# A change to a kernel

A Trainium2 kernel in raw Bass. Each change is traced through the code before it is run; then its result is given, and at the end why.

## The inputs

From the reference program:

~~~python
kernel_name = 'mk_prb_d1_jaxref_r4_f01439'
_drawn_inputs = setup_inputs
def setup_inputs(seed: int=0):
    np.random.seed(seed)
    _w = jnp.asarray
    def _L0_attn_setup():
        import jax, jax.numpy as jnp
        import numpy as np
        D_MODEL = 256
        NUM_HEADS = 16
        D_K = D_MODEL // NUM_HEADS
        ROPE_THETA = 10000.0
        def _apply_rope(t):
            S, dk = (t.shape[-2], t.shape[-1])
            inv_freq = 1.0 / ROPE_THETA ** (jnp.arange(0, dk, 2) / dk)
            angles = jnp.outer(jnp.arange(S), inv_freq)
            cos = jnp.repeat(jnp.cos(angles), 2, axis=-1).astype(t.dtype)
            sin = jnp.repeat(jnp.sin(angles), 2, axis=-1).astype(t.dtype)
            t_even = t[..., 0::2]
            t_odd = t[..., 1::2]
            t_rot = jnp.stack([-t_odd, t_even], axis=-1).reshape(t.shape)
            return t * cos + t_rot * sin
        key = jax.random.key(seed)
        kx, kq, kk, kv, ko = jax.random.split(key, 5)
        B, S = (4, 512)
        std = (2.0 / (D_MODEL + D_MODEL)) ** 0.5
        def w(k):
            return jax.random.truncated_normal(k, -3.0, 3.0, (D_MODEL, D_MODEL), jnp.float32) * std
        return {'x': jax.random.normal(kx, (B, S, D_MODEL), jnp.float32), 'Wq': w(kq), 'Wk': w(kk), 'Wv': w(kv), 'Wo': w(ko)}
    _L0_attn_in = _L0_attn_setup()
    def _L0_ffn_setup():
        import jax, jax.numpy as jnp
        import numpy as np
        B, S, H, E = (2, 512, 256, 16)
        key = jax.random.key(seed)
        k0, k1, k2, k3 = jax.random.split(key, 4)
        tokens = jax.random.normal(k0, (B, S, H), dtype=jnp.float32)
        gate_w = jax.random.normal(k1, (E, H), dtype=jnp.float32) * H ** (-0.5)
        expert_w = jax.random.normal(k2, (E, H, H), dtype=jnp.float32) * H ** (-0.5)
        expert_b = jax.random.normal(k3, (E, H), dtype=jnp.float32) * 0.01
        return {'tokens': tokens, 'gate_w': gate_w, 'expert_w': expert_w, 'expert_b': expert_b}
    _L0_ffn_in = _L0_ffn_setup()
    _d = {'L0_attn_x': _L0_attn_in['x'], 'L0_attn_Wq': _L0_attn_in['Wq'], 'L0_attn_Wk': _L0_attn_in['Wk'], 'L0_attn_Wv': _L0_attn_in['Wv'], 'L0_attn_Wo': _L0_attn_in['Wo'], 'L0_ffn_gate_w': _L0_ffn_in['gate_w'], 'L0_ffn_expert_w': _L0_ffn_in['expert_w'], 'L0_ffn_expert_b': _L0_ffn_in['expert_b']}
    _x0 = _d['L0_attn_x']
    _d['L0_attn_x'] = jax.random.normal(jax.random.fold_in(jax.random.key(seed), 1), (8, 1024, 256), dtype=_x0.dtype)
    del _x0
    return _d
def setup_inputs(seed=0):
    import zlib
    import numpy as np
    out = dict(_drawn_inputs(seed))
    spreads = {}
    factors = {'L0_ffn_expert_b': 26.919}
    for name, (base, spread) in spreads.items():
        noise = np.random.default_rng([zlib.crc32(name.encode()), seed]).standard_normal(out[name].shape)
        drawn = base * np.exp(spread * noise) if base else spread * noise
        out[name] = jnp.asarray(drawn.astype(out[name].dtype))
    for name, factor in factors.items():
        out[name] = (out[name] * factor).astype(out[name].dtype)
    return out
~~~

## The kernel

This version passes the check below. Parts that the changes do not touch are left out, as marked.

~~~python
from contextlib import ExitStack
import numpy as np
import concourse.bass as bass
from concourse import mybir
F32 = mybir.dt.float32
BF16 = mybir.dt.bfloat16
I32 = mybir.dt.int32
ALU = mybir.AluOpType
ACT = mybir.ActivationFunctionType
X = mybir.AxisListType.X
ds = bass.ds
P = 128
B, S, D = 8, 1024, 256
H, DK = 16, 16
G = 4
HG = H // G
GD = HG * DK
C = D // P
TB = S // P
T = B * TB
N = B * S
E = 16
MT = 2 * N // P + E
PAIRS = MT // 2
PU = 6
B_MOE, B_COMB = 2, 5
# ... lines 27 to 31 left out
HALF = S // 2
# ... lines 33 to 37 left out
STEPS = [(1, j) for j in range(8)] + [(0, j) for j in range(4)]
NS = len(STEPS)
# ... lines 40 to 43 left out
CREDIT = 2
# ... lines 45 to 52 left out
def first_q(k):
    hf, j = STEPS[k]
    return max(HALF * hf, P * j)
def width(k):
    return HALF * (STEPS[k][0] + 1) - first_q(k)
def is_diag(k):
    hf, j = STEPS[k]
    return j * P >= HALF * hf
def wait(eng, sem, value):
    if isinstance(value, int) and value <= 0:
        return
    eng.wait_ge(sem, value)
def wait_apart(eng, sem, value, tick):
    eng.wait_ge(sem, value)
    eng.sem_inc(tick, 1)
def build(nc, a):
    xnt_d = nc.dram_tensor("xnt_scratch", [B, P, C, S], F32, kind="Internal").ap()
    xn_d = nc.dram_tensor("xn_scratch", [N, D], F32, kind="Internal").ap()
    h_d = nc.dram_tensor("h_scratch", [N, D], F32, kind="Internal").ap()
    y_d = nc.dram_tensor("y_scratch", [MT * P, D], F32, kind="Internal").ap()
    list_d = nc.dram_tensor("list_scratch", [P * MT, 1], I32, kind="Internal").ap()
    part_d = [nc.dram_tensor(f"part_scratch{i}", [3, 2, DK, HG * S], BF16, kind="Internal").ap() for i in range(2)]
    bias_d = nc.dram_tensor("bias_scratch", [3, E, D], BF16, kind="Internal").ap()
    max_d = [nc.dram_tensor(f"max_scratch{i}", [3, HG, TB, P], BF16, kind="Internal").ap() for i in range(2)]
    x_rows = a["x"].rearrange("b s d -> (b s) d")
    out_rows = a["out"].rearrange("b s d -> (b s) d")
    with ExitStack() as ctx:
        def sb(name, shape, dt=F32, to=ctx):
            return to.enter_context(nc.sbuf_tensor(name, shape, dt))
# ... lines 82 to 85 left out
        headsum = sb("headsum", [P, 2 * HG], BF16)
        wv = sb("wv", [P, C, D])
# ... lines 88 to 103 left out
        s_tick = sem("s_tick")
        with ExitStack() as p1:
# ... lines 106 to 167 left out
            with nc.Block() as block:
# ... lines 169 to 219 left out
                def _(dve):
# ... lines 221 to 270 left out
                    src = logits[:, TB:TB + T, :]
                    for s in range(2):
# ... lines 273 to 277 left out
                        if s == 0:
                            then(dve.scalar_tensor_tensor(work[1][:], hot[0][:], BIG, logit, ALU.mult, ALU.add))
                            src = work[1][:]
# ... lines 281 to 347 left out
                def _(act):
# ... lines 349 to 351 left out
                    with act.Fori(0, B // XS) as i:
                        for par in range(XS):
# ... lines 354 to 358 left out
                            for q in range(4):
                                act.wait_ge(s_turn, 4 * n + q + 1)
                                act.activation(xt[par % 2][:].rearrange("p c (t s) -> p t c s", s=P)[:, 2 * q:2 * q + 2],
                                               turn[q][:].rearrange("p (t c) s -> p t c s", c=C), ACT.Copy).then_inc(s_xt, 1)
# ... lines 363 to 365 left out
        xT = sb("xT", [P, C, S])
        rot_a = sb("rot_a", [P, S])
        rot_b = sb("rot_b", [P, S])
        qk = sb("qk", [P, S])
        parts = sb("parts", [P, 3, S], BF16)
# ... lines 371 to 377 stand in the diff
        attn = sb("attn", [P, TB, D])
        attn_t = sb("attn_t", [P, C, S])
        resid = [sb(f"resid{i}", [P, 2, D]) for i in range(2)]
        maxrow = sb("maxrow", [2 * DK, 3, P], BF16)
        nmax = sb("nmax", [P, 1])
# ... lines 383 to 392 left out
        y_m = [sb(f"y_m{i}", [P, 2, D]) for i in range(2)]
        pick_c = pick_m
        y_c = [x_m[0], x_m[1]]
        h_c = [y_m[0][:, 0, :], y_m[1][:, 0, :]]
        last_x = ew[:].rearrange("p e c d -> p (e c) d")[:, 0:TB]
        last_y = ew[:].rearrange("p e c d -> p (e c) d")[:, TB:3 * TB].rearrange("p (t s) d -> p t s d", s=2)
        def ps(name, shape, dt=F32):
            return ctx.enter_context(nc.psum_tensor(name, shape, dt))
        st_ps = [ps(f"st_ps{i}", [P, 2, HALF]) for i in range(2)]
        acc = ps("acc", [P, HALF])
# ... lines 403 to 409 stand in the diff
        s_ = {n: sem("s_" + n) for n in names}
        s_load = [sem(f"s_load{i}") for i in range(2)]
        s_res_in = [sem(f"s_res_in{i}") for i in range(2)]
        s_res_out = [sem(f"s_res_out{i}") for i in range(2)]
        s_xm = [sem(f"s_xm{i}") for i in range(3)]
        s_yst = [sem(f"s_yst{i}") for i in range(2)]
        s_yc = [sem(f"s_yc{i}") for i in range(2)]
        s_last_y = [sem(f"s_last_y{i}") for i in range(len(LAST))]
        s_hc = [sem(f"s_hc{i}") for i in range(2)]
        s_oc = [sem(f"s_oc{i}") for i in range(2)]
        def kind(b):
            return "plain" if b < B_MOE else "moe" if b < B_COMB else "comb"
        def walk(eng, unit, before_comb=None):
            for b in range(B_MOE):
                for g in range(G):
                    unit(b, g, "plain")
            with eng.Fori(B_MOE, B_COMB) as b:
                for g in range(G):
                    unit(b, g, "moe")
            if before_comb:
                before_comb()
            with eng.Fori(B_COMB, B_LAST) as b:
                for g in range(G):
# ... lines 433 to 438 stand in the diff
            return not (isinstance(b, int) and b == 0)
        def has_next(b, g):
            return not (isinstance(b, int) and b == B_LAST and g == G - 1)
        def pair0(b, g):
# ... lines 443 to 445 left out
        def per_unit(b):
            return CU_LAST if isinstance(b, int) and b >= B_LAST else CU
        def tile_c0(b, g):
            return G * CU * (b - B_COMB) + per_unit(b) * g
        def crounds(b, g):
            return G * CU // 2 * (b - B_COMB) + per_unit(b) // 2 * g
        with nc.Block() as block:
            @block.tensor
            def _(pe):
# ... lines 455 to 477 stand in the diff
                    pe.transpose(m0[0:1, 0:P], nmax[:], ident[:]).then_inc(s_["nt_full"], 1)
                def find_max(n, sl, rnd):
                    wait_apart(pe, s_["flagged"], n + 1, s_tick)
                    v = pe.value_load(flag[0:1, 0:1], min_val=0, max_val=1)
                    with pe.If(v > 0):
                        wait_apart(pe, s_load[sl], 16 * (NLOAD * rnd + 6), s_tick)
                        with pe.Fori(0, TB) as i:
                            for w in range(2 * HG):
                                h, half = w // 2, w % 2
                                pe.wait_ge(s_["slow_dve"], CREDIT + SLOW_DVE * n + 2 * (2 * HG * i + w))
# ... lines 488 to 496 left out
                def scores(u, g, k, pr):
                    hf, j = STEPS[k]
                    sl = g % 2
                    wait(pe, s_["exp"], EX * u + 2 * k + pr - 1)
                    for hh in range(2):
                        h = 2 * pr + hh
                        last = pe.matmul(st_ps[pr][:, hh, 0:width(k)], k_op[sl][0:99, h, j * P:(j + 1) * P],
                                         q_op[sl][0:99, h, first_q(k):first_q(k) + width(k)], start=True, stop=not is_diag(k))
# ... lines 505 to 522 stand in the diff
                    bank = m1 if half == 0 else m0
                    wait(pe, s_["o_copied"], 2 * u + half + 1)
                    for t in range(4):
                        last = pe.transpose(bank[:, t * P:(t + 1) * P], o_t[half][:, t * P:(t + 1) * P], ident[:])
# ... lines 527 to 546 left out
                def expert_product(m, p):
# ... lines 548 to 554 left out
                    last.then_inc(s_["mm_full"], 1)
                def unit(b, g, kd):
                    u = G * b + g
                    n, gn = u + 1, (g + 1) % G
                    bn = b + (1 if g == G - 1 else 0)
                    prev, nxt = has_prev(b, g), has_next(b, g)
# ... lines 561 to 567 stand in the diff
                        done["w"] = G * b if has_prev_batch(b) else 0
                    def free(*kinds):
                        take([(kk + "_used", done[kk] + (CREDIT if kk in ("mt", "mm") else 0)) for kk in kinds if not (isinstance(done[kk], int) and done[kk] <= 0)])
                    if moe and g == 0:
                        wait(pe, s_["ew_in"], 16)
                    gap = NS // per_unit(b)
                    for k in range(NS):
                        if k == 0:
# ... lines 576 to 598 stand in the diff
                            out_turn(u - 1, 1)
                            done["o"] += 1
                        if moe and k % 2 == 1:
                            free("mm", "v", "n", "e")
                            expert_product(m + k // 2, k // 2)
                            done["mm"] += 1
                        if tail and k in (4, 5):
                            wait(pe, s_["o_used"], 2 * u)
                            free("qk", "mt", "o", "e")
                            attn_turn(b - 1, 2 * (k - 4), m1)
                            done["e"] += 1
# ... lines 610 to 633 stand in the diff
                            free("qk", "mt", "w")
                            out_turn(u, 0)
# ... lines 636 to 647 stand in the diff
                U = G * B
                values(U - 1, G - 1, NS - 2)
                values(U - 1, G - 1, NS - 1)
                out_turn(U - 1, 1)
                wait(pe, s_["o_used"], 2 * U)
                for i in range(4):
                    wait(pe, s_["e_used"], 4 * (B - 1) + i - 1)
                    attn_turn(B - 1, i, (m1, m2)[i % 2])
                for i in range(4):
                    wait(pe, s_["w_used"], 4 * (B - 1) + i - 1)
                    wait(pe, s_["e_used"], 4 * (B - 1) + i + 1)
                    out_project(B - 1, i, (m0, acc)[i % 2])
            @block.scalar
            def _(act):
                def exps(u, k, pr):
                    wait(act, s_["pv"], NS * u + k - 2)
# ... lines 664 to 673 stand in the diff
                    act.activation(squares[:], qk[:], ACT.Square).then_inc(s_["sq"], 1)
                def copy_o(u, half):
                    wait(act, s_["pv"], NS * u + (8, 12)[half])
                    wait(act, s_["o_used"], 2 * (u - 1) + half + 1)
                    act.activation(o_t[half][:], acc[:], ACT.Copy).then_inc(s_["o_copied"], 1)
                def copy_attn(bp, i, bank):
# ... lines 680 to 682 left out
                    act.activation(attn_t[:].rearrange("p c (t s) -> p t c s", s=P)[:, t0:t0 + 2],
                                   bank[:].rearrange("p (t c s) -> p t c s", t=2, c=C), ACT.Copy).then_inc(s_["e_used"], 1)
                def copy_tokens(m, p):
                    wait(act, s_["mt_full"], CREDIT + m + 1)
                    wait(act, s_["mm_full"], CREDIT + m - 1)
                    act.activation(xt_m[p % 2][:].rearrange("p t c s -> p (t c s)"), m1[:], ACT.Copy).then_inc(s_["mt_used"], 1)
                def unit(b, g, kd):
                    u = G * b + g
                    n = u + 1
                    prev, nxt = has_prev(b, g), has_next(b, g)
                    tail = g == 0 and has_prev_batch(b)
                    moe = kd == "moe"
                    m = pair0(b, g) if moe else None
                    gap = NS // per_unit(b)
                    for k in range(NS):
                        exps(u, k, 0)
# ... lines 699 to 728 stand in the diff
                    dve.tensor_tensor(rot_a[:, cols], bank[:], cosT[:, cols], ALU.mult)
                    dve.stream_shuffle(rot_b[:, cols], bank[:], [i ^ HG for i in range(32)]).then_inc(s_["qk_used"], 1)
                def split(n):
                    wait(dve, s_["rot"], 2 * n + 2)
                    wait(dve, s_["part_out"], 16 * n)
                    dve.tensor_copy(parts[:, 0, :], qk[:]).then_inc(s_["split"], 1)
                    wait(dve, s_["split"], 4 * n + 1)
                    dve.tensor_tensor(rot_a[:], qk[:], parts[:, 0, :], ALU.subtract).then_inc(s_["split"], 1)
                    wait(dve, s_["split"], 4 * n + 2)
                    dve.tensor_copy(parts[:, 1, :], rot_a[:]).then_inc(s_["split"], 1)
                    wait(dve, s_["split"], 4 * n + 3)
# ... lines 740 to 746 stand in the diff
                    wait(dve, s_["nt_used"], n + 1)
                    wait(dve, s_["slow_pe"], SLOW_PE * n)
                    dve.tensor_scalar(flag[:], nbound[:], NORM2, None, ALU.is_gt).then_inc(s_["flagged"], 1)
                    wait_apart(dve, s_["flagged"], n + 1, s_tick)
                    if not (isinstance(n, int) and n == 0):
                        wait_apart(dve, s_["max_out"], 16 * n, s_tick)
                    v = dve.value_load(flag[0:1, 0:1], min_val=0, max_val=1)
                    with dve.If(v > 0):
                        find_max(n)
                    with dve.Else():
                        dve.sem_inc(s_["slow_dve"], SLOW_DVE)
                        dve.memset(maxrow[:], 0.0).then_inc(s_["maxready"], 1)
                def find_max(n):
                    c0 = CREDIT + SLOW_DVE * n
                    tmp = rot_a[:, 0:HALF]
                    with dve.Fori(0, TB) as i:
                        for w in range(2 * HG):
                            h, half = w // 2, w % 2
                            at = 2 * HG * i + w
# ... lines 766 to 781 left out
                def normalise(u, g, half):
                    bank = (m1 if half == 0 else m0)[:].rearrange("p (t h d) -> p t h d", t=4, h=HG)
                    t0 = 4 * (1 - half)
                    wait(dve, s_["o_full"], 2 * u + half + 1)
                    dve.reciprocal(inv[:], bank[:, :, :, DK]).then_inc(s_["o_inv"], 1)
                    wait(dve, s_["o_inv"], 2 * u + half + 1)
                    dve.tensor_tensor(attn[:, t0:t0 + 4, g * GD:(g + 1) * GD].rearrange("p t (h d) -> p t h d", h=HG),
                                      bank[:, :, :, 0:DK], inv[:].unsqueeze(3).broadcast_to([P, 4, HG, DK]), ALU.mult).then_inc(s_["o_used"], 1)
                def add_resid(bp, i, bank):
                    wait(dve, s_["w_full"], 4 * bp + i + 1)
# ... lines 792 to 797 stand in the diff
                    dve.tensor_scalar(y_m[p % 2][:].rearrange("p t d -> p (t d)"), m2[:], 0.0, None, ALU.max).then_inc(s_["mm_used"], 1)
                def combine(b, g, i):
                    c = tile_c0(b, g) + i
                    wait(dve, s_yc[i % 2], 32 * (crounds(b, g) + i // 2 + 1))
                    wait(dve, s_hc[i % 2], 16 * (crounds(b, g) + i // 2 + 1))
                    dve.scalar_tensor_tensor(h_c[i % 2], y_c[i % 2][:, 0, :], w_top[:, 0, ds(c, 1)], h_c[i % 2], ALU.mult, ALU.add).then_inc(s_["h_c1"], 1)
                    wait(dve, s_["h_c1"], c + 1)
                    dve.scalar_tensor_tensor(h_c[i % 2], y_c[i % 2][:, 1, :], w_top[:, 1, ds(c, 1)], h_c[i % 2], ALU.mult, ALU.add).then_inc(s_["combined"], 1)
# ... lines 806 to 813 left out
                def unit(b, g, kd):
                    u = G * b + g
                    n = u + 1
                    prev, nxt = has_prev(b, g), has_next(b, g)
                    tail = g == 0 and has_prev_batch(b)
                    moe = kd == "moe"
# ... lines 820 to 840 stand in the diff
                            combine_last(g - 1)
                        if k == 10:
                            if tail:
                                wait(dve, s_["e_full"], 4 * b)
                            normalise(u, g, 0)
                dve.sem_inc(s_["combined"], CREDIT)
                dve.sem_inc(s_["slow_dve"], CREDIT)
# ... lines 848 to 857 stand in the diff
                walk(dve, unit)
                U = G * B
                normalise(U - 1, G - 1, 1)
                dve.wait_ge(s_["last_sum"], 2 * len(LAST))
                for i in range(4):
                    t0 = (4, 6, 0, 2)[i]
                    dve.wait_ge(s_["w_full"], 4 * (B - 1) + i + 1)
                    rows = last_x[:, t0:t0 + 2].rearrange("p t d -> p (t d)")
                    dve.tensor_tensor(rows, (m0, acc)[i % 2][:], rows, ALU.add).then_inc(s_["w_used"], 1)
            @block.gpsimd
            def _(pool):
                def rotate(n, hf):
                    cols = slice(hf * HALF, (hf + 1) * HALF)
                    wait(pool, s_["qk_used"], 2 * n + hf + 1)
                    pool.tensor_tensor(rot_b[:, cols], rot_b[:, cols], sinT[:, cols], ALU.mult).then_inc(s_["rot_mul"], 1)
                    wait(pool, s_["split"], 4 * n)
                    wait(pool, s_["sq"], n)
                    wait(pool, s_["rot_mul"], 2 * n + hf + 1)
                    pool.tensor_tensor(qk[:, cols], rot_a[:, cols], rot_b[:, cols], ALU.add).then_inc(s_["rot"], 1)
# ... lines 877 to 888 left out
                def gather_outputs(c, sl):
# ... lines 890 to 895 left out
                    for s in range(2):
                        pool.indirect_dma_start(y_c[sl][:, s, :], None, y_d,
                                                bass.IndirectOffsetOnAxis(ap=pick_c[sl][:, s:s + 1], axis=0)).then_inc(s_yc[sl], 16)
                def gather_last(i):
                    for t in LAST[i]:
                        for s in range(2):
                            pool.indirect_dma_start(last_y[:, t, s, :], None, y_d,
                                                    bass.IndirectOffsetOnAxis(ap=y_row[:, s, T - TB + t:T - TB + t + 1], axis=0)).then_inc(s_last_y[i], 16)
                def unit(b, g, kd):
                    u = G * b + g
                    n = u + 1
# ... lines 907 to 914 stand in the diff
                            gather_tokens(pair0(b, g) + k // 2 + 2, (k // 2 + 2) % 3)
                        if kd == "comb" and k % gap == 0:
                            i = k // gap + 1
                            if not (isinstance(b, int) and tile_c0(b, g) + i >= T - TB):
# ... lines 919 to 921 left out
                    if kd == "plain" and isinstance(b, int) and b == B_MOE - 1 and g == G - 1:
                        pool.wait_ge(s_["scattered"], 16 * 2 * T)
# ... lines 924 to 945 left out
                pool.wait_ge(s_["mm_full"], CREDIT + PAIRS)
# ... lines 947 to 949 left out
            def _(sp):
                def wait_sp(sem, value):
                    if isinstance(value, int):
                        wait(sp, sem, value)
# ... lines 954 to 965 stand in the diff
                    sp.dma_start(flat(q_op[sl][48:80]), again(d[1, 0], 2)).then_inc(s_load[sl], 16)
                    sp.dma_start(flat(q_op[sl][80:96]), d[2, 0]).then_inc(s_load[sl], 16)
                    sp.dma_start(flat(k_op[sl][0:48]), d[0:3, 1]).then_inc(s_load[sl], 16)
                    sp.dma_start(flat(k_op[sl][48:80]), d[0:2, 1]).then_inc(s_load[sl], 16)
                    sp.dma_start(flat(k_op[sl][80:96]), d[0, 1]).then_inc(s_load[sl], 16)
                def flat(v):
# ... lines 972 to 980 stand in the diff
                    t0 = (4, 6, 0, 2)[i]
                    wait_sp(s_res_out[i % 2], 16 * (2 * bp + i // 2))
                    sp.dma_start(resid[i % 2][:], x_rows[ds(bp * S + t0 * P, 2 * P)].rearrange("(t p) d -> p t d", p=P)).then_inc(s_res_in[i % 2], 16)
                def store_h(bp, i):
# ... lines 985 to 1001 stand in the diff
                    prev, nxt = has_prev(b, g), has_next(b, g)
                    tail = g == 0 and has_prev_batch(b)
                    moe = kd == "moe"
                    m = pair0(b, g) if moe else None
                    c0 = tile_c0(b, g) if kd == "comb" else None
                    gap = NS // per_unit(b)
                    for k in range(NS):
                        if k == 2 and g == G - 2 and nxt and not (isinstance(b, int) and b == B_LAST):
                            load_xT(b + 1)
# ... lines 1011 to 1058 stand in the diff
                    sp.wait_ge(s_["w_used"], 4 * (B - 1) + i + 1)
                    sp.dma_start(out_rows[(B - 1) * S + t0 * P:(B - 1) * S + (t0 + 2) * P].rearrange("(t p) d -> p t d", p=P), last_x[:, t0:t0 + 2]).then_inc(s_["last_out"], 16)
                sp.wait_ge(s_["last_out"], 16 * 4)
                for i in range(2):
                    sp.wait_ge(s_oc[i], 16 * ((T - TB) // 2 + 1))
# ... lines 1064 to 1101 left out
~~~

## The check

Each version is built for the chip and then run in the instruction-level simulator with its race detector on. The run must end, and the outputs must be finite and agree with the reference within bounds. A version can fail by a data race, a semaphore race, a deadlock, NaN or inf, wrong values, a read of memory that it has not written, or a refusal by the build. The simulator fills memory that was never written with NaN and refuses most reads of bytes that still belong to an earlier tile.

## Change 1, to the kernel above

~~~diff
--- before.py
+++ after.py
@@ -371,7 +371,8 @@
         squares = sb("squares", [P, S], BF16)
         q_op = [sb(f"q_op{i}", [P, HG, S], BF16) for i in range(2)]
         k_op = [sb(f"k_op{i}", [P, HG, S], BF16) for i in range(2)]
-        v_op = [sb(f"v_op{i}", [P, TB, HG, 2 * DK]) for i in range(2)]
+        v_op = sb("v_op", [P, TB, H, DK + 1])
+        v_last = sb("v_last", [P, TB, HG, DK])
         prob = [sb(f"prob{i}", [P, HG, HALF]) for i in range(3)]
         o_t = [sb(f"o_t{i}", [P, HALF]) for i in range(2)]
         inv = sb("inv", [P, 4, HG])
@@ -403,7 +404,7 @@
         m0 = ps("m0", [P, HALF])
         m1 = ps("m1", [P, HALF])
         m2 = ps("m2", [P, HALF])
-        names = ("xT_in xT_used qk_full qk_used rot_mul rot split sq v_full v_used n_full n_used nt_full "
+        names = ("xT_in xT_used qk_full qk_used rot_mul rot split sq v_full v_used v_moved n_full n_used nt_full "
                  "nt_used st exp pmask pv o_copied o_full o_inv o_used e_full e_used w_full w_used "
                  "flagged maxready slow_pe slow_dve ones scattered listed ew_in "
                  "mt_full mt_used mm_full mm_used y_bias y_relu picked pick_c_made h_c1 combined zeroed last_x last_out last_sum part_out max_out").split()
@@ -433,6 +434,10 @@
                     unit(b, g, "comb")
             for g in range(G):
                 unit(B_LAST, g, "comb")
+        def qk_step(kd, hf):
+            return 0 if hf == 0 else 2 if kd == "moe" else 1
+        def qk_bank(kd, hf):
+            return m1 if hf == 1 and kd != "moe" else m0
         def has_prev(b, g):
             return not (isinstance(b, int) and b == 0 and g == 0)
         def has_prev_batch(b):
@@ -455,23 +460,22 @@
                 def take(sems):
                     for name, value in sems:
                         wait(pe, s_[name], value)
-                def project_qk(n, gn, hf, bn):
+                def project_qk(n, gn, hf, bn, bank):
                     if gn == 0 and hf == 0:
                         wait(pe, s_["xT_in"], 16 * (bn + 1))
-                    bank = (m0, m1)[hf]
                     for c in range(C):
                         last = pe.matmul(bank[:], wqk[:, gn, c, :], xT[:, c, hf * HALF:(hf + 1) * HALF], start=(c == 0), stop=(c == C - 1))
                     last.then_inc(s_["qk_full"], 1)
-                def project_v(n, gn):
-                    for t in range(TB):
+                def project_v(bn, i):
+                    for t in range(2):
                         for c in range(C):
-                            last = pe.matmul(m2[:, t * GD:(t + 1) * GD], xT[:, c, t * P:(t + 1) * P], wv[:, c, gn * GD:(gn + 1) * GD],
+                            last = pe.matmul(m2[:, t * D:(t + 1) * D], xT[:, c, (2 * i + t) * P:(2 * i + t + 1) * P], wv[:, c, :],
                                              start=(c == 0), stop=(c == C - 1))
                     last.then_inc(s_["v_full"], 1)
                 def norms(n):
                     wait(pe, s_["sq"], n + 1)
                     for t in range(TB):
-                        last = pe.matmul(m2[:, t * 2 * HG:(t + 1) * 2 * HG], squares[:, t * P:(t + 1) * P], headsum[:], start=True, stop=True)
+                        last = pe.matmul(m0[:, t * 2 * HG:(t + 1) * 2 * HG], squares[:, t * P:(t + 1) * P], headsum[:], start=True, stop=True)
                     last.then_inc(s_["n_full"], 1)
                 def norm_turn(n):
                     wait(pe, s_["n_used"], n + 1)
@@ -505,18 +509,21 @@
                         if is_diag(k):
                             last = pe.matmul(st_ps[pr][:, hh, 0:P], identb[:], future[:], start=False, stop=True)
                     last.then_inc(s_["st"], 1)
-                def values(u, g, k):
+                def values(u, g, k, b=None):
                     hf, j = STEPS[k]
                     sl = g % 2
                     first, final = j == 0, k in (7, 11)
                     if first:
                         wait(pe, s_["o_copied"], 2 * u + (1 - hf))
                         if k == 0:
-                            wait(pe, s_["v_used"], u + 1)
+                            if g == 0:
+                                wait(pe, s_["v_used"], 4 * (b + 1))
+                            if g == G - 1:
+                                wait(pe, s_["v_moved"], b + 1)
                     wait(pe, s_["exp"], EX * u + 2 * k + 2)
                     at = first_q(k) - HALF * hf
                     for h in range(HG):
-                        last = pe.matmul(acc[32 * h:32 * h + 32, at:at + width(k)], v_op[sl][:, j, h, :], prob[k % 3][:, h, 0:width(k)],
+                        last = pe.matmul(acc[32 * h:32 * h + DK + 1, at:at + width(k)], v_op[:, j, HG * g + h, :], prob[k % 3][:, h, 0:width(k)],
                                          start=first, stop=final, tile_position=(0, 32 * h))
                     last.then_inc(s_["pv"], 1)
                 def out_turn(u, half):
@@ -561,7 +568,7 @@
                     tail = g == 0 and has_prev_batch(b)
                     moe = kd == "moe"
                     m = pair0(b, g) if moe else None
-                    done = {"qk": 2 * n, "v": n, "n": n, "nt": n, "o": 2 * u - 1, "e": G * (b - 1) if g == 0 else 0,
+                    done = {"qk": 2 * n, "v": 4 * (b + 1), "n": n, "nt": n, "o": 2 * u - 1, "e": G * (b - 1) if g == 0 else 0,
                             "w": G * (b - 1) if g == 0 else 0, "mt": m if moe else PAIRS if kd == "comb" and g == 0 else 0,
                             "mm": m if moe else PAIRS if kd == "comb" and g == 0 else 0}
                     if g == 1:
@@ -576,23 +583,20 @@
                             wait(pe, s_load[g % 2], 16 * NLOAD * ((u // 2 + 1) if isinstance(u, int) else (2 * b + g // 2 + 1)))
                         scores(u, g, k, 0)
                         scores(u, g, k, 1)
-                        if k == 9 and nxt:
+                        if k == 7 and nxt:
                             find_max(n, (g + 1) % 2, (n // 2) if isinstance(n, int) else 2 * b + (g + 1) // 2)
-                        if k == 0 and nxt:
-                            free("nt", "o", "w")
-                            project_qk(n, gn, 0, bn)
-                            done["qk"] += 1
                         if moe and k % 2 == 0:
                             free("mt", "qk", "o", "e", "w")
                             expert_turn(b, g, k // 2)
                             done["mt"] += 1
-                        if k == 1 and nxt:
-                            free("o", "mt", "w")
-                            project_qk(n, gn, 1, bn)
-                            done["qk"] += 1
-                        if k == 2 and nxt:
-                            free("mm", "n", "e")
-                            project_v(n, gn)
+                        for hf in range(2):
+                            if k == qk_step(kd, hf) and nxt:
+                                free("n", "nt", "o", "w", *(["mt"] if qk_bank(kd, hf) is m1 else ["qk"] if hf else []))
+                                project_qk(n, gn, hf, bn, qk_bank(kd, hf))
+                                done["qk"] += 1
+                        if k in (2, 4, 6, 8) and g == G - 1 and nxt:
+                            free("mm", "v", "e")
+                            project_v(bn, k // 2 - 1)
                             done["v"] += 1
                         if k == 3 and prev:
                             free("qk", "w")
@@ -610,24 +614,23 @@
                             free("v", "mm")
                             attn_turn(b - 1, 2 * (k - 4) + 1, m2)
                             done["e"] += 1
-                        if k == 6 and nxt:
-                            free("v", "mm", "e")
+                        if k == 5 and nxt:
+                            free("qk", "o", "nt", "w")
                             norms(n)
                             done["n"] += 1
+                        if k == 6 and nxt:
+                            norm_turn(n)
+                            done["nt"] += 1
                         if tail and k in (7, 9):
-                            free("qk", "o", "nt", "w")
+                            free("qk", "o", "n", "nt", "w")
                             wait(pe, s_["e_used"], 4 * (b - 1) + k - 6)
                             out_project(b - 1, k - 7, m0)
                             done["w"] += 1
                             free("mt", "e", "w")
                             out_project(b - 1, k - 6, m1)
                             done["w"] += 1
-                        if k == 8 and nxt:
-                            free("o", "qk", "w")
-                            norm_turn(n)
-                            done["nt"] += 1
                         if k >= 2:
-                            values(u, g, k - 2)
+                            values(u, g, k - 2, b)
                         elif prev:
                             values(u - 1, (g - 1) % G, NS - 2 + k)
                         if k == 10:
@@ -636,12 +639,13 @@
                             done["o"] += 1
                 pe.sem_inc(s_["mm_full"], CREDIT)
                 pe.sem_inc(s_["mt_full"], CREDIT)
-                project_qk(0, 0, 0, 0)
-                project_qk(0, 0, 1, 0)
-                project_v(0, 0)
-                wait(pe, s_["v_used"], 1)
+                project_qk(0, 0, 0, 0, m0)
+                project_qk(0, 0, 1, 0, m1)
+                for i in range(4):
+                    wait(pe, s_["v_used"], i)
+                    project_v(0, i)
+                wait(pe, s_["qk_used"], 2)
                 norms(0)
-                wait(pe, s_["qk_used"], 2)
                 norm_turn(0)
                 find_max(0, 0, 0)
                 walk(pe, unit)
@@ -664,10 +668,24 @@
                     wait(act, s_["st"], EX * u + 2 * k + pr + 1)
                     act.activation(prob[k % 3][:, 2 * pr:2 * pr + 2, 0:width(k)], st_ps[pr][:, :, 0:width(k)], ACT.Exp,
                                    scale=SCALE).then_inc(s_["exp"], 1)
-                def copy_v(n, sl):
-                    wait(act, s_["v_full"], n + 1)
-                    wait(act, s_["pv"], NS * (n - 1))
-                    act.activation(v_op[sl][:, :, :, 0:DK], m2[:].rearrange("p (t h d) -> p t h d", t=TB, h=HG), ACT.Copy).then_inc(s_["v_used"], 1)
+                def copy_v(bn, i):
+                    wait(act, s_["v_full"], 4 * bn + i + 1)
+                    wait(act, s_["pv"], NS * (G * bn - 1))
+                    src = m2[:].rearrange("p (t h d) -> p t h d", t=2, h=H)
+                    act.activation(v_op[:, 2 * i:2 * i + 2, 0:H - HG, 0:DK], src[:, :, 0:H - HG], ACT.Copy)
+                    wait(act, s_["v_moved"], bn)
+                    act.activation(v_last[:, 2 * i:2 * i + 2], src[:, :, H - HG:H], ACT.Copy).then_inc(s_["v_used"], 1)
+                def store_y(m, p):
+                    wait_apart(act, s_["mm_used"], CREDIT + m + 1, s_tick)
+                    act.dma_start(y_d[ds(2 * m * P, 2 * P)].rearrange("(t p) d -> p t d", p=P), y_m[p % 2][:]).then_inc(s_yst[p % 2], 16)
+                def load_h(b, g, i):
+                    c = tile_c0(b, g) + i
+                    wait_apart(act, s_oc[i % 2], 16 * (crounds(b, g) + i // 2 + 1), s_tick)
+                    act.dma_start(h_c[i % 2], h_d[ds(c * P, P)]).then_inc(s_hc[i % 2], 16)
+                def store_out(b, g, i):
+                    c = tile_c0(b, g) + i
+                    wait_apart(act, s_["combined"], CREDIT + c + 1, s_tick)
+                    act.dma_start(out_rows[ds(c * P, P)], h_c[i % 2]).then_inc(s_oc[i % 2], 16)
                 def square(n):
                     wait(act, s_["rot"], 2 * n + 2)
                     wait(act, s_["n_full"], n)
@@ -699,30 +717,44 @@
                         exps(u, k, 1)
                         if moe and k % 2 == 0:
                             copy_tokens(m + k // 2, k // 2)
-                        if k == 2 and nxt:
-                            copy_v(n, (g + 1) % 2)
                         if k == 2 and prev:
                             copy_o(u - 1, 1)
+                        if k in (2, 4, 6, 8) and g == G - 1 and nxt:
+                            copy_v(b + 1, k // 2 - 1)
+                        if moe and k % 2 == 0 and k >= 2:
+                            store_y(m + k // 2 - 1, k // 2 - 1)
+                        if kd == "comb" and k % gap == 0 and k > 0:
+                            store_out(b, g, k // gap - 1)
+                        if kd == "comb" and k % gap == 1:
+                            i = k // gap + 1
+                            if isinstance(b, int) and g == 1 and i == 1:
+                                for q in range(2):
+                                    act.wait_ge(s_res_out[q], 16 * 2 * (B - 1))
+                            if not (isinstance(b, int) and tile_c0(b, g) + i >= T - TB):
+                                load_h(b, g, i)
                         if tail and k in (4, 5):
                             copy_attn(b - 1, 2 * (k - 4), m1)
                             copy_attn(b - 1, 2 * (k - 4) + 1, m2)
-                        if k == 5 and nxt:
+                        if k == 4 and nxt:
                             square(n)
                         if k == 9:
                             copy_o(u, 0)
                 act.sem_inc(s_["mt_used"], CREDIT)
                 act.wait_ge(s_["ones"], 1)
-                copy_v(0, 0)
+                for i in range(4):
+                    copy_v(0, i)
                 square(0)
-                walk(act, unit)
+                def y_stored():
+                    for i in range(2):
+                        act.wait_ge(s_yst[i], 16 * (PAIRS // 2 + 1))
+                walk(act, unit, y_stored)
                 U = G * B
                 copy_o(U - 1, 1)
                 for i in range(4):
                     copy_attn(B - 1, i, (m1, m2)[i % 2])
             @block.vector
             def _(dve):
-                def rotate(n, hf):
-                    bank = (m0, m1)[hf]
+                def rotate(n, hf, bank):
                     cols = slice(hf * HALF, (hf + 1) * HALF)
                     wait(dve, s_["qk_full"], 2 * n + hf + 1)
                     wait(dve, s_["split"], 4 * n)
@@ -740,7 +772,7 @@
                     dve.tensor_tensor(parts[:, 2, :], rot_a[:], parts[:, 1, :], ALU.subtract).then_inc(s_["split"], 1)
                 def norm_max(n):
                     wait(dve, s_["n_full"], n + 1)
-                    dve.tensor_reduce(nmax[:], m2[:, 0:TB * 2 * HG], X, ALU.max).then_inc(s_["n_used"], 1)
+                    dve.tensor_reduce(nmax[:], m0[:, 0:TB * 2 * HG], X, ALU.max).then_inc(s_["n_used"], 1)
                 def bound(n, sl):
                     wait(dve, s_["nt_full"], n + 1)
                     dve.tensor_reduce(nbound[:], m0[0:1, 0:P], X, ALU.max).then_inc(s_["nt_used"], 1)
@@ -792,6 +824,10 @@
                     wait(dve, s_res_in[i % 2], 16 * (2 * bp + i // 2 + 1))
                     dve.tensor_tensor(resid[i % 2][:].rearrange("p t d -> p (t d)"), bank[:], resid[i % 2][:].rearrange("p t d -> p (t d)"),
                                       ALU.add).then_inc(s_["w_used"], 1)
+                def move_v(b):
+                    wait(dve, s_["v_used"], 4 * (b + 1))
+                    wait(dve, s_["pv"], NS * G * b)
+                    dve.tensor_copy(v_op[:, :, H - HG:H, 0:DK], v_last[:]).then_inc(s_["v_moved"], 1)
                 def relu(b, g, p):
                     wait(dve, s_["mm_full"], CREDIT + pair0(b, g) + p + 1)
                     wait(dve, s_yst[p % 2], 16 * (round0(b, g, 2) + p // 2 + 1))
@@ -820,21 +856,24 @@
                     m = pair0(b, g) if moe else None
                     gap = NS // per_unit(b)
                     for k in range(NS):
-                        if k in (0, 1) and nxt:
-                            rotate(n, k)
+                        for hf in range(2):
+                            if k == qk_step(kd, hf) and nxt:
+                                rotate(n, hf, qk_bank(kd, hf))
                         if k == 3 and prev:
                             normalise(u - 1, (g - 1) % G, 1)
                         if moe and k % 2 == 1:
                             relu(b, g, k // 2)
-                        if k == 4 and nxt:
+                        if k == (4 if moe else 3) and nxt:
                             split(n)
+                        if k == 5 and nxt:
+                            norm_max(n)
                         if k == 6 and nxt:
-                            norm_max(n)
+                            bound(n, (g + 1) % 2)
+                        if k == 7 and g == 0:
+                            move_v(b)
                         if tail and k in (7, 9):
                             add_resid(b - 1, k - 7, m0)
                             add_resid(b - 1, k - 6, m1)
-                        if k == 8 and nxt:
-                            bound(n, (g + 1) % 2)
                         if kd == "comb" and k % gap == gap - 1:
                             combine(b, g, k // gap)
                         if kd == "comb" and isinstance(b, int) and g > 0 and k == 10:
@@ -848,10 +887,10 @@
                 dve.sem_inc(s_["mm_used"], CREDIT)
                 dve.memset(k_op[0][96:99, :, :], 1.0)
                 dve.memset(k_op[1][96:99, :, :], 1.0)
-                dve.memset(v_op[0][:, :, :, DK:2 * DK], 1.0)
-                dve.memset(v_op[1][:, :, :, DK:2 * DK], 1.0).then_inc(s_["ones"], 1)
-                rotate(0, 0)
-                rotate(0, 1)
+                dve.memset(acc[:], 0.0)
+                dve.memset(v_op[:, :, :, DK:DK + 1], 1.0).then_inc(s_["ones"], 1)
+                rotate(0, 0, m0)
+                rotate(0, 1, m1)
                 split(0)
                 norm_max(0)
                 bound(0, 0)
@@ -907,8 +946,9 @@
                     nxt = has_next(b, g)
                     gap = NS // per_unit(b)
                     for k in range(NS):
-                        if k in (0, 1) and nxt:
-                            rotate(n, k)
+                        for hf in range(2):
+                            if k == qk_step(kd, hf) and nxt:
+                                rotate(n, hf)
                         if kd == "plain" and k < 8:
                             scatter(8 * u + k)
                         if kd == "moe" and k % 2 == 1:
@@ -954,12 +994,13 @@
                     else:
                         wait_apart(sp, sem, value, s_tick)
                 def load_xT(bn):
-                    wait_sp(s_["v_full"], 4 * bn)
+                    wait_sp(s_["qk_full"], 2 * G * bn)
                     sp.dma_start(xT[:], xnt_d[ds(bn, 1)].rearrange("o p c s -> p (o c) s")).then_inc(s_["xT_in"], 16)
-                def stack(n, sl):
+                def store_parts(n, sl):
                     wait_sp(s_["split"], 4 * n + 4)
+                    sp.dma_start(part_d[sl].rearrange("r w d (h s) -> (w d h) r s", h=HG), parts[:]).then_inc(s_["part_out"], 16)
+                def load_parts(n, sl):
                     wait_sp(s_["st"], EX * (n - 1))
-                    sp.dma_start(part_d[sl].rearrange("r w d (h s) -> (w d h) r s", h=HG), parts[:]).then_inc(s_["part_out"], 16)
                     wait_sp(s_["part_out"], 16 * (n + 1))
                     d = part_d[sl]
                     sp.dma_start(flat(q_op[sl][0:48]), again(d[0, 0], 3)).then_inc(s_load[sl], 16)
@@ -972,9 +1013,10 @@
                     return v.rearrange("p h s -> p (h s)")
                 def again(v, times):
                     return bass.AP(tensor=v.tensor, offset=v.offset, ap=[[0, times]] + [list(q) for q in v.ap])
-                def load_max(n, sl):
+                def store_max(n, sl):
                     wait_sp(s_["maxready"], n + 1)
                     sp.dma_start(max_d[sl].rearrange("r h t s -> (h t) r s"), maxrow[:]).then_inc(s_["max_out"], 16)
+                def load_max(n, sl):
                     wait_sp(s_["max_out"], 16 * (n + 1))
                     sp.dma_start(q_op[sl][96:99], max_d[sl].rearrange("r h t s -> r h (t s)")).then_inc(s_load[sl], 16)
                 def load_resid(bp, i):
@@ -985,17 +1027,13 @@
                     t0 = (4, 6, 0, 2)[i]
                     wait_sp(s_["w_used"], 4 * bp + i + 1)
                     sp.dma_start(h_d[ds(bp * S + t0 * P, 2 * P)].rearrange("(t p) d -> p t d", p=P), resid[i % 2][:]).then_inc(s_res_out[i % 2], 16)
-                def store_y(m, p):
-                    wait_sp(s_["mm_used"], CREDIT + m + 1)
-                    sp.dma_start(y_d[ds(2 * m * P, 2 * P)].rearrange("(t p) d -> p t d", p=P), y_m[p % 2][:]).then_inc(s_yst[p % 2], 16)
-                def load_h(b, g, i):
-                    c = tile_c0(b, g) + i
-                    wait_sp(s_oc[i % 2], 16 * (crounds(b, g) + i // 2 + 1))
-                    sp.dma_start(h_c[i % 2], h_d[ds(c * P, P)]).then_inc(s_hc[i % 2], 16)
-                def store_out(b, g, i):
-                    c = tile_c0(b, g) + i
+                def store_last_y(m):
+                    wait_sp(s_["mm_used"], CREDIT + m + PU)
+                    sp.dma_start(y_d[ds(2 * (m + PU - 1) * P, 2 * P)].rearrange("(t p) d -> p t d", p=P), y_m[1][:]).then_inc(s_yst[1], 16)
+                def store_last_out(b, g):
+                    c = tile_c0(b, g) + per_unit(b) - 1
                     wait_sp(s_["combined"], CREDIT + c + 1)
-                    sp.dma_start(out_rows[ds(c * P, P)], h_c[i % 2]).then_inc(s_oc[i % 2], 16)
+                    sp.dma_start(out_rows[ds(c * P, P)], h_c[1]).then_inc(s_oc[1], 16)
                 def unit(b, g, kd):
                     u = G * b + g
                     n = u + 1
@@ -1011,48 +1049,42 @@
                         if tail and k == 0:
                             load_resid(b - 1, 0)
                             load_resid(b - 1, 1)
+                        if k == 4 and nxt:
+                            store_parts(n, (g + 1) % 2)
                         if k == 5 and nxt:
-                            stack(n, (g + 1) % 2)
-                        if moe and k % 2 == 1 and k >= 3:
-                            store_y(m + k // 2 - 1, k // 2 - 1)
-                        if tail and k == 8:
-                            store_h(b - 1, 0)
-                            store_h(b - 1, 1)
-                            load_resid(b - 1, 2)
-                            load_resid(b - 1, 3)
-                        if k == 9 and nxt:
+                            load_parts(n, (g + 1) % 2)
+                        if k == 7 and nxt:
+                            store_max(n, (g + 1) % 2)
+                        if k == 8 and nxt:
                             load_max(n, (g + 1) % 2)
+                        if tail and k == 9:
+                            for i in range(2):
+                                store_h(b - 1, i)
+                            for i in range(2):
+                                load_resid(b - 1, i + 2)
                         if tail and k == 11:
                             store_h(b - 1, 2)
                             store_h(b - 1, 3)
-                            if kd == "comb":
-                                pass
-                        if kd == "comb" and isinstance(b, int) and k == 0:
-                            if g == 0:
-                                sp.wait_ge(s_["mm_full"], CREDIT + PAIRS)
-                                sp.dma_start(last_x, x_rows[(B - 1) * S:B * S].rearrange("(t p) d -> p t d", p=P)).then_inc(s_["last_x"], 16)
-                            if g == 1:
-                                for i in range(2):
-                                    sp.wait_ge(s_res_out[i], 16 * 2 * (B - 1))
-                        if kd == "comb" and k % gap == 0:
-                            i = k // gap + 1
-                            if not (isinstance(b, int) and tile_c0(b, g) + i >= T - TB):
-                                load_h(b, g, i)
-                        if kd == "comb" and k % gap == gap - 1:
-                            store_out(b, g, k // gap)
+                        if kd == "comb" and isinstance(b, int) and k == 0 and g == 0:
+                            sp.wait_ge(s_["mm_full"], CREDIT + PAIRS)
+                            sp.dma_start(last_x, x_rows[(B - 1) * S:B * S].rearrange("(t p) d -> p t d", p=P)).then_inc(s_["last_x"], 16)
                     if moe:
-                        store_y(m + PU - 1, PU - 1)
+                        store_last_y(m)
+                    if kd == "comb":
+                        store_last_out(b, g)
+                load_xT(0)
                 for i in range(2):
                     sp.sem_inc(s_yst[i], 16)
                     sp.sem_inc(s_oc[i], 16)
-                load_xT(0)
                 sp.dma_start(ew[:], a["expert_wT"].rearrange("e (c p) d -> p e c d", p=P)).then_inc(s_["ew_in"], 16)
-                stack(0, 0)
+                store_parts(0, 0)
+                load_parts(0, 0)
+                store_max(0, 0)
                 load_max(0, 0)
                 def first_h():
                     for i in range(2):
                         sp.wait_ge(s_yst[i], 16 * (PAIRS // 2 + 1))
-                    load_h(B_COMB, 0, 0)
+                    sp.dma_start(h_c[0], h_d[0:P]).then_inc(s_hc[0], 16)
                 walk(sp, unit, first_h)
                 for i in range(4):
                     t0 = (4, 6, 0, 2)[i]
~~~

### Trace

1. Hunks in order.
- `v_op` becomes one `[P, TB, H, DK+1]` tensor, and `v_last` `[P, TB, HG, DK]` is new.
- Semaphore `v_moved` is new. `qk_step`/`qk_bank` choose the step and the bank (m0/m1).
- PE: `project_v` becomes four calls per batch into m2, norms move to m0, and values write 17 rows per head.
- PE unit: `done["v"]`, the step numbers and the frees change; so does the prologue.
- ACT: `copy_v` is split, and `store_y`, `load_h`, `store_out` and `y_stored` arrive.
- DVE: bank arguments, `move_v`, step numbers, memsets of acc and of the ones column.
- Pool: the rotate step.
- SP: `load_xT` waits on `qk_full`; `stack` and `load_max` are split; the last y and last out stores stay here, and `first_h` is direct.

2. Space. v_op was 2·8·4·32·4 = 8192 B; now 8·16·17·4 + 8·4·16·4 = 8704 + 2048 = 10752 B, a growth of 2560 B. The total cannot be formed because allocations are left out.

3. Shapes. `src` is m2 as [128,2,16,16]. Heads 0..11 go to `v_op[:, 2i:2i+2, 0:12, 0:16]` and heads 12..15 to `v_last`, [128,2,4,16] on both sides. `move_v` is [128,8,4,16] both ways. A `project_v` output is 2·256 = 512 fp32, one bank. The t=1 start clears the bits after t=0 has finished accumulating, so nothing is lost.

4. Are acc rows 32h+17..32h+31 ever written, since `copy_o` reads `acc[:]`? `dve.memset(acc[:], 0.0)` writes them before the `ones` increment. ACT waits `ones` before copy_v, and PE's first values wait `v_used` 4, so the memset precedes both. Per the Trainium skill's PSUM page, a start matmul clears bits and not data, so the zeros persist. j=0 covers all 512 columns with start, so later widths accumulate properly. `normalise` reads columns 0..16 only.

5. Does v of batch b+1 overwrite heads still in use? In unit (b,3), copy_v waits `pv` ≥ 12(4(b+1)−1), meaning all units through (b,2), whose last values PE issues at k=0,1. It writes heads 0..11 while unit (b,3) reads 12..15. For b=0 the wait is 36. `v_last` is rewritten after `v_moved` ≥ b+1, from move_v(b) at (b,0), k=7. move_v waits `pv` ≥ 48b, so the former batch's readers of heads 12..15 are done, and `v_used` ≥ 4(b+1). Values at g=0 wait `v_used` 4(b+1), at g=3 `v_moved` b+1. Values called with b=None have k=10 or 11, never 0. Ordered both ways.

6. The first copy of the pair carries no increment; the second does. ACT's queue is strict FIFO by the Trainium skill's PSUM page, and both read the bank that `v_used` releases.

7. m2 counts. `done["v"]` starts at 4(b+1) and rises to 4(b+2) in g=3. project_v frees mm, v and e; expert_product at odd k frees v. In a moe g=3 unit at k=2, PE waits relu(0), which DVE does at k=1. At k=3 it waits copy_v(…,0), which ACT does at k=2. No cycle.

8. m0 in a moe unit: hf0 at k=0 frees n, nt, o, w. hf1 at k=2 adds qk, value 2n+1, DVE's k=0 rotate. out_turn at k=3 frees qk (2n+2). norms at k=5 free o=2u, which is DVE's normalise at k=3. norm_turn at k=6 waits `n_used` n+1 from DVE's k=5. out_project at k=7 frees nt from `bound` at k=6. Every reader of m0 is waited for.

9. m1 in plain and comb: hf1 at k=1 frees o (2u−1, the half 0 normalise), mt and w; attn_turn at k=4 frees qk. PE and DVE take the bank from the same `qk_bank(kd, hf)` with the unit's own kd. In moe, expert_turn uses m1 at even k and hf1 stays away.

10. Order of the norm chain. Pool adds hf1 at k=1 or 2, split runs at 3 or 4, square at ACT k=4, norms at 5, norm_max at 5, turn and bound at 6, find_max at 7. SP stores parts at 4, loads at 5, stores max at 7 and loads it at 8. Outside find_max, each wait looks back to an equal or earlier step. In a tail, ACT copies attn before square at k=4; PE's attn turns at 4 do not need sq. The body of PE's find_max is left out; its bank use is not judged.

11. Can `store_parts(n)` overwrite part_d[n%2] while loads of n−2 still read it, now that the `st` wait moved away? split(n) needs rot, then qk_full of n, which PE issues in unit n−1 after waiting the whole s_load count for unit n−2. The loads had landed. The q_op/k_op writes keep `st` ≥ EX(n−1) in load_parts, and load_max follows it on SP. s_load still gets six plus one.

12. xT: load_xT(b+1) waits `qk_full` 8(b+1), the count after unit (b,2) projects n=4b+3. The old project_v(b) calls precede that on PE. Unit (b,3) waits `xT_in` before projecting, and its project_v comes later.

13. y stores. ACT stores p=0..4 at even k 2..10; SP stores p=5, y_m[1], after `mm_used` CREDIT+m+6. Two issuers raise s_yst[1], yet relu waits the previous slot store before the next, so one is in flight. 36 stores plus the credit give the 37·16 that y_stored and first_h wait for.

14. h tiles. CU is left out. T−TB=56 over two comb batches and the last allows CU=4 with CU_LAST=6 (32+24), or 6 with 2. The second would load tile 48 before batch 6 is stored, so 4 and 6 are taken, gaps 3 and 2. load_h i=1 at k=1 waits s_oc[1] for the former unit's last tile, which SP stores after its loop once DVE's k=11 combine is done. i=2 at k=4 waits the tile 0 store issued at k=3; i=4 at k=10 waits the tile 2 store from k=9. In the last batch, i=6 at k=11 waits tile 4 stored at k=10. per_unit−1 is odd, so `h_c[1]` is right.

15. Does ACT know that h_d rows have landed? SP waits s_res_out in load_resid at each tail; that reaches DVE through res_in, PE through `w_used`, then ACT through st. Batch 5 loads reach tile 16 (h batch 2, confirmed in (4,0)); batch 6 reaches tile 32 (h batch 4, confirmed in (6,0)); (7,0) reaches tile 38, also h batch 4. From tile 39 on, ACT itself waits `s_res_out` 16·14 at g=1, i=1, supplied by SP at (7,0) k=11.

16. Tail on SP: store_h 0,1 at k=9 waits add_resid at k=7; load_resid 2,3 follows; DVE's k=9 add waits for it. No circle. The resid slots are reloaded after s_res_out.

17. Prologue: project_v(0,i) waits `v_used` i; norms(0) waits `qk_used` 2 before m0. DVE's rotates need only project_qk. `s_tick` in ACT's wait_apart is not waited on in printed lines.

18. Weighing: no fault was found. The riskiest access is copy_v's overwrite of v_op heads 0..11 during (b,3), closed by `wait(act, s_["pv"], NS * (G * bn - 1))`. Next is ACT's read of h_d, closed by its s_res_out wait. What remains open is unseen: the space total and find_max's bank. The forecast is a pass.

Verdict before the run: it passes the check (chance of passing: 80 in 100).

### Result

The version passed the check.

## Why change 1 passed

A near version failed with a data race:

~~~text
RaceCondition: Single-core race (core 0)
WRITE(y_m1) without proper synchronization with prior op READ(y_m1) that updates s_yst1 to 592, but this WRITE only waited on s_yst1 >= 560. Both are SDMA packets (numbered per (queue, engine) ring, over the whole run, in the order their producers registered them): prior is packets on HWDGE queue of SP (qSPDynamicHW) engines 0,1,2,3,4,5,6,7,8,9,10,11,12,13,14,15 (#280 on engine 0); current is packets on HWDGE queue of Activation (qActDynamicHW) engines 0,1,2,3,4,5,6,7,8,9,10,11,12,13,14,15 (#60 on engine 0): different DMA queues, and nothing but a waited semaphore orders packets across queues. [cut]
[cut]
~~~

From that version to this one:

~~~diff
--- before.py
+++ after.py
@@ -745,5 +745,8 @@
                     copy_v(0, i)
                 square(0)
-                walk(act, unit)
+                def y_stored():
+                    for i in range(2):
+                        act.wait_ge(s_yst[i], 16 * (PAIRS // 2 + 1))
+                walk(act, unit, y_stored)
                 U = G * B
                 copy_o(U - 1, 1)
~~~

The easiest break is the reuse of `y_m[1]` once its last store has moved away from the loads. `h_c[1]` is `y_m[1][:, 0, :]`. In the moe units SP's `store_last_y` reads `y_m[1]`; in the comb units ACT's `load_h` writes `h_c[1]`. `load_h` waits only on `s_oc`, whose early credit says nothing about that store.

Slot 1 gets three stores in each of 12 moe units, 36 in all, plus one credit: 37 · 16 = 592. The near version walks ACT without the hook, and its message says that the write had waited only for `s_yst1` 560. That value likely reached ACT through the relu of pair 69, ahead of its own last stores. The message names the prior read on SP's queue and the write on Activation's.

`y_stored` makes ACT wait for `16 * (PAIRS // 2 + 1)` = 592 on both slots before the first comb unit. SP's `first_h` holds the same wait, but by itself it orders only what SP issues; in this kernel nothing carries it to ACT before the `load_h` at k=1. The deciding rule, that nothing but a waited semaphore orders packets across queues, is in the message. The Trainium skill's DMA page agrees: the ordering available is the completion semaphore, waited in full by the issuing engine.

On a chip. No chip run of this version is shown, and a pass in the simulator leaves that open.

The trace in hindsight. The forecast was right. Step 13 came closest: it recounted 36 stores plus the credit as 37·16 and named both `y_stored` and `first_h`. It used them only to match a count, and never said that `load_h` on ACT overwrites `y_m[1]` while SP's last store may still read it. Step 14 followed `s_oc` alone for `h_c[1]`, and step 18 ranked other accesses as riskiest. Steps 2 and 10 left the space total and the bank of `find_max` open, and step 14 inferred `CU` from left-out lines; the pass settles that the build found room and that no race was reported in this run.

To carry over. When DMAs on one buffer are divided between two issuing engines, check that the engine which refills the buffer waits for the full completion count of the other engine's last read, itself or through a chain of waits that reaches it before the refill, also where the buffer is reused under another name.
